# A change to a kernel

A Trainium2 kernel in Tile for eight cores. Each change is traced through the code before it is run; then its result is given, and at the end why.

## The inputs

From the reference program:

~~~python
kernel_name = 'mk_seq_preln_d1_jaxref_r8_d914cf'
_drawn_inputs = setup_float32
def setup_float32(seed: int=0):
    np.random.seed(seed)
    _w = jnp.asarray
    def _L0_attn_setup():
        import jax, jax.numpy as jnp
        import numpy as np
        N_HEADS = 16
        HEAD_DIM = 64
        DIM = 128
        BATCH = 2
        SEQ = 256
        key = jax.random.key(0)
        ks = jax.random.split(key, 6)
        hd = N_HEADS * HEAD_DIM
        scale_in = 1.0 / np.sqrt(DIM)
        scale_out = 1.0 / np.sqrt(hd)
        return {'x': jax.random.normal(ks[0], (BATCH, SEQ, DIM), dtype=jnp.float32), 'Wq': jax.random.normal(ks[1], (DIM, hd), dtype=jnp.float32) * scale_in, 'Wk': jax.random.normal(ks[2], (DIM, hd), dtype=jnp.float32) * scale_in, 'Wv': jax.random.normal(ks[3], (DIM, hd), dtype=jnp.float32) * scale_in, 'Wo': jax.random.normal(ks[4], (hd, DIM), dtype=jnp.float32) * scale_out, 'bo': jnp.zeros((DIM,), dtype=jnp.float32)}
    _L0_attn_in = _L0_attn_setup()
    def _L0_ffn_setup():
        import jax, jax.numpy as jnp
        import numpy as np
        NUM_EXPERTS = 160
        TOP_K = 8
        ROUTED_SCALE = 2.5
        HIDDEN = 128
        INTER = 64
        key = jax.random.key(0)
        ks = jax.random.split(key, 7)
        B, S = (1, 256)
        return {'hidden_states': jax.random.normal(ks[0], (B, S, HIDDEN), dtype=jnp.float32), 'router_w': jax.random.normal(ks[1], (NUM_EXPERTS, HIDDEN), dtype=jnp.float32) * 0.02, 'expert_bias': jnp.zeros((NUM_EXPERTS,), dtype=jnp.float32), 'w_gate': jax.random.normal(ks[2], (NUM_EXPERTS, INTER, HIDDEN), dtype=jnp.float32) * 0.02, 'w_down': jax.random.normal(ks[3], (NUM_EXPERTS, HIDDEN, INTER), dtype=jnp.float32) * 0.02, 'w_gate_shared': jax.random.normal(ks[4], (INTER, HIDDEN), dtype=jnp.float32) * 0.02, 'w_down_shared': jax.random.normal(ks[5], (HIDDEN, INTER), dtype=jnp.float32) * 0.02}
    _L0_ffn_in = _L0_ffn_setup()
    _d = {'L0_attn_x': _L0_attn_in['x'], 'L0_attn_Wq': _L0_attn_in['Wq'], 'L0_attn_Wk': _L0_attn_in['Wk'], 'L0_attn_Wv': _L0_attn_in['Wv'], 'L0_attn_Wo': _L0_attn_in['Wo'], 'L0_attn_bo': _L0_attn_in['bo'], 'L0_ffn_router_w': _L0_ffn_in['router_w'], 'L0_ffn_expert_bias': _L0_ffn_in['expert_bias'], 'L0_ffn_w_gate': _L0_ffn_in['w_gate'], 'L0_ffn_w_down': _L0_ffn_in['w_down'], 'L0_ffn_w_gate_shared': _L0_ffn_in['w_gate_shared'], 'L0_ffn_w_down_shared': _L0_ffn_in['w_down_shared']}
    _x0 = _d['L0_attn_x']
    _d['L0_attn_x'] = jax.random.normal(jax.random.fold_in(jax.random.key(0), 1), (16, 256, 128), dtype=_x0.dtype)
    del _x0
    return _d
def setup_float32(seed=0):
    import zlib
    import numpy as np
    out = dict(_drawn_inputs(seed))
    spreads = {'L0_attn_bo': (0.0, 0.1), 'L0_ffn_expert_bias': (0.0, 0.578)}
    factors = {'L0_ffn_router_w': 3.685,
     'L0_ffn_w_gate': 3.522,
     'L0_ffn_w_down': 3.508,
     'L0_ffn_w_gate_shared': 3.117,
     'L0_ffn_w_down_shared': 3.07}
    for name, (base, spread) in spreads.items():
        noise = np.random.default_rng([zlib.crc32(name.encode()), seed]).standard_normal(out[name].shape)
        drawn = base * np.exp(spread * noise) if base else spread * noise
        out[name] = jnp.asarray(drawn.astype(out[name].dtype))
    for name, factor in factors.items():
        out[name] = (out[name] * factor).astype(out[name].dtype)
    return out
def setup_inputs():
    return {k: jnp.asarray(v).astype(jnp.bfloat16) for k, v in setup_float32(0).items()}
~~~

## The kernel

This version passes the check below. Lines that stand in the diff are not repeated here, as marked.

~~~python
# ... lines 1 to 3 stand in the diff
BF = mybir.dt.bfloat16
F32 = mybir.dt.float32
# ... lines 6 to 11 stand in the diff
        "L0_attn_x": (MESH, None, None),
        "L0_ffn_w_gate": (MESH, None, None),
        "L0_ffn_w_down": (MESH, None, None),
    }
def kernel(tc, ins, outs):
    nc = tc.nc
    x_in = ins["L0_attn_x"]
    out = outs[0]
    NT, NB, H, D, E, NP = 4, 2, 16, 64, 160, 8
    groups = [list(range(8))]
    from contextlib import ExitStack
    ctx = ExitStack()
    with ctx:
# ... lines 25 to 51 stand in the diff
        rw_b = const.tile([32, 128], BF, name="rw_b")
        nc.sync.dma_start(out=rw_a[:], in_=ins["L0_ffn_router_w"][0:128, :])
        nc.sync.dma_start(out=rw_b[:], in_=ins["L0_ffn_router_w"][128:160, :])
        wo = const.tile([128, 8, 128], BF, name="wo")
        nc.sync.dma_start(out=wo[:], in_=ins["L0_attn_Wo"][:, :].rearrange("(k p) d -> p k d", p=128))
        wgs = const.tile([64, 128], BF, name="wgs")
        wds = const.tile([128, 64], BF, name="wds")
        nc.sync.dma_start(out=wgs[:], in_=ins["L0_ffn_w_gate_shared"][:, :])
        nc.sync.dma_start(out=wds[:], in_=ins["L0_ffn_w_down_shared"][:, :])
        eb_b = const.tile([128, E], BF, name="eb_b")
        nc.sync.dma_start(out=eb_b[:], in_=ins["L0_ffn_expert_bias"][:].partition_broadcast(128))
# ... lines 63 to 90 stand in the diff
                    scalar2=rs[:, i : i + 1],
# ... lines 92 to 300 stand in the diff
~~~

## The check

Each version is built for the chip and then run in the instruction-level simulator with its race detector on. The run must end, and the outputs must be finite and agree with the reference within bounds. A version can fail by a data race, a semaphore race, a deadlock, NaN or inf, wrong values, a read of memory that it has not written, or a refusal by the build. The simulator fills memory that was never written with NaN and refuses most reads of bytes that still belong to an earlier tile. Tile gives a tile its slot at its first write; tiles of one tag take their slots in the order in which the code first writes them, while other ready work may be reordered; a deadlock over slots is found when the kernel is built.

## Change 1, to the kernel above

~~~diff
--- before.py
+++ after.py
@@ -1,3 +1,4 @@
+import re
 import concourse.bass as bass
 from concourse import mybir
 from concourse.masks import make_identity
@@ -6,6 +7,23 @@
 ACTF = mybir.ActivationFunctionType
 ALU = mybir.AluOpType
 AX = mybir.AxisListType
+ORDER = """
+xT0 xTc0 xT1 q02 xTc1 k00 q02e k03 k10 k00e k03e q01 k10e k01 q01e q03 k01e q00 q03e k02 A1 k02e q00e v10 A3 E1 v10e v01 k13 wg1 v01e E3 q11
+A7 k13e wg0 wg1e q11e A4 v00 E7 wg0e wd1 wd0 v00e E4 k12 A2 wd0e B1 E2 wd1e A6 B4 N1 q12 E6 N4 A0 q13 q12e v31 E0 A5 k12e v11 q13e v31e B0
+v11e A14 N0 v20 E5 v30 v20e B3 B2 v30e N3 B6 A15 E14 N2 sw N6 T0 E15 swc A11 B7 T0e E11 B5 k11 N7 O0 k11e v21 A10 X0 v21e A13 N5 q10 E10 B11
+La0 T1 N11 E13 B14 A9 q10e B10 E9 Lb0 A12 T1e R0 E12 Rc0 A8 N14 L0 O1 Lg0 E8 N10 B9 G0 Ka0 Th0 B12 Pb0 N9 G1 U0 Kb0 B8 X1 B13 N12 C0 La1 S10
+N13 Ss0 gt0 G2 U1 C0e S20 B15 N8 U2 G3 N15 T2 U3 Lb1 gs0 G4 T2e R1 T3 U4 Rc1 G5 Sx0 T3e L1 S11 G6 U5 Lg1 O3 Ka1 U6 O2 M0 G7 X3 Ss1 X2 Th1 M1
+G8 Pb1 U7 S21 La2 D0 Sx1 D1 U8 M2 G9 La3 gt1 D2 U9 Kb1 gs1 G10 M3 C1 U10 G11 Lb3 C1e D3 U11 M4 G12 Lb2 R3 D4 M5 U12 G13 Rc3 M6 L3 R2 G14 U13
+Rc2 M7 L2 D5 U14 Lg2 D6 Lg3 M8 D7 Th2 Th3 Ka2 D8 Pb3 Pb2 M9 S13 gt2 G15 Ss3 gs2 G16 U15 M10 D9 Ka3 S12 U16 S23 D10 Sx3 G17 M11 Ss2 gt3 G18
+Kb3 U17 M12 S22 C3 gs3 U18 D11 C3e G19 M13 G20 U19 F0 D12 M14 D13 U20 Sx2 M15 G21 D14 Kb2 U21 M16 C2 M17 D15 C2e G22 D16 M18 U22 G23 M19 D17
+U23 G24 D18 U24 G25 D19 U25 G26 F1 M20 U26 G27 D20 M21 U27 G28 M22 D21 U28 G29 M23 D22 U29 M24 G30 D23 M25 U30 G31 M26 D24 U31 G32 M27 D25
+U32 G33 M28 D26 U33 G34 M29 D27 U34 G35 M30 D28 U35 D29 M31 G36 F2 M32 G37 U36 D30 D31 U37 M33 D32 M34 D33 M35 G38 G39 M36 U38 D34 D35 U39
+M37 D36 M38 D37 M39 D38 D39 F3
+"""
+ENG = dict(p.split(":") for p in """
+q00e:D k00e:A q01e:D k01e:A q02e:A k02e:A q03e:D k03e:D v00e:D v01e:D v10e:D v11e:A q10e:D k10e:A q11e:D k11e:D q12e:D k12e:D q13e:A k13e:D
+v20e:D v21e:A v30e:A v31e:D wg0e:D wd0e:D wg1e:A wd1e:D T0e:D C0e:D T1e:D C1e:D T2e:D C2e:D T3e:D C3e:D
+""".split())
 MESH = ("core_a", "core_b", "hbm")
 def input_shard_spec():
     return {
@@ -25,27 +43,25 @@
         const = ctx.enter_context(tc.tile_pool(name="const", bufs=1))
         work = ctx.enter_context(tc.tile_pool(name="work", bufs=2))
         pexp = ctx.enter_context(tc.tile_pool(name="pexp", bufs=5))
-        cbp = ctx.enter_context(tc.tile_pool(name="cbp", bufs=11))
-        moe = ctx.enter_context(tc.tile_pool(name="moe", bufs=4))
+        cbp = ctx.enter_context(tc.tile_pool(name="cbp", bufs=12))
+        moe = ctx.enter_context(tc.tile_pool(name="moe", bufs=3))
         dram = ctx.enter_context(tc.tile_pool(name="dram", bufs=1, space=bass.MemoryType.DRAM))
-        ps2 = ctx.enter_context(tc.tile_pool(name="ps2", bufs=3, space=bass.MemoryType.PSUM))
-        ps1 = ctx.enter_context(tc.tile_pool(name="ps1", bufs=2, space=bass.MemoryType.PSUM))
+        ps2 = ctx.enter_context(tc.tile_pool(name="ps2", bufs=2, space=bass.MemoryType.PSUM))
+        ps1 = ctx.enter_context(tc.tile_pool(name="ps1", bufs=4, space=bass.MemoryType.PSUM))
         x_sb = const.tile([128, NT, 128], BF, name="x_sb")
         nc.sync.dma_start(
             out=x_sb[:].rearrange("p (b t) d -> p b (t d)", b=2), in_=x_in[:, :, :].rearrange("b (p t) d -> p b (t d)", t=2)
         )
-        wg_n = const.tile([128, 10, 128], BF, name="wg_n")
-        nc.scalar.dma_start(
-            out=wg_n[:], in_=ins["L0_ffn_w_gate"][:, :, :].rearrange("(k a) i h -> (a i) k h", a=2)
-        )
-        wd_n = const.tile([128, 20, 64], BF, name="wd_n")
-        nc.sync.dma_start(out=wd_n[:], in_=ins["L0_ffn_w_down"][:, :, :].rearrange("e h i -> h e i"))
         wq = const.tile([128, 1024], BF, name="wq")
         wk = const.tile([128, 1024], BF, name="wk")
         wv = const.tile([128, 1024], BF, name="wv")
         nc.scalar.dma_start(out=wq[:], in_=ins["L0_attn_Wq"][:, :])
         nc.sync.dma_start(out=wk[:], in_=ins["L0_attn_Wk"][:, :])
         nc.scalar.dma_start(out=wv[:], in_=ins["L0_attn_Wv"][:, :])
+        wg_n = const.tile([128, 10, 128], BF, name="wg_n")
+        nc.sync.dma_start(out=wg_n[:], in_=ins["L0_ffn_w_gate"][:, :, :].rearrange("e i h -> (e i) h").rearrange("(p f) h -> p f h", f=10))
+        wd_n = const.tile([128, 20, 64], BF, name="wd_n")
+        nc.sync.dma_start(out=wd_n[:], in_=ins["L0_ffn_w_down"][:, :, :].rearrange("e h i -> h e i"))
         bo_b = const.tile([128, 128], BF, name="bo_b")
         nc.sync.dma_start(out=bo_b[:], in_=ins["L0_attn_bo"][:].partition_broadcast(128))
         rw_a = const.tile([128, 128], BF, name="rw_a")
@@ -63,28 +79,42 @@
         ident = const.tile([128, 128], BF, name="ident")
         make_identity(nc, ident[:])
         mhalf = const.tile([128, NT], F32, name="mhalf")
-        nc.vector.memset(mhalf[:], -0.5)
         warm = const.tile([128, 512], BF, name="warm")
-        nc.vector.memset(warm[:], 0.0)
-        va = const.tile([128, NT, H, 65], BF, name="va")
+        va = [[const.tile([128, 8, 65], BF, name=f"va{t}{h}") for h in range(2)] for t in range(NT)]
         wgsT = const.tile([128, 128], BF, name="wgsT")
         wdsT = const.tile([128, 128], BF, name="wdsT")
-        pwarm = ps2.tile([128, 2, 512], F32, name="pwarm", tag="two")
-        for i in range(10):
-            nc.tensor.matmul(pwarm[:, 0, :], lhsT=warm[:, 0:128], rhs=warm[:], start=True, stop=True)
-        def layernorm(src, dst, n):
-            st = work.tile([128, n, 6], F32, name="ln_st")
-            mv = work.tile([128, n, 2], F32, name="ln_mv")
+        xn = const.tile([128, NT, 128], BF, name="xn")
+        xnT = [const.tile([128, 256], BF, name=f"xnT{b}") for b in range(NB)]
+        wmine = [const.tile([128, 10, 128], BF, name=f"wmine{h}") for h in range(2)]
+        wallg = const.tile([128, 8, 1280], BF, name="wallg")
+        walld = const.tile([128, 8, 1280], BF, name="walld")
+        qT = [[const.tile([128, 2, 256], BF, name=f"qT{b}{h}") for h in range(4)] for b in range(NB)]
+        kT = [[const.tile([128, 2, 256], BF, name=f"kT{b}{h}") for h in range(4)] for b in range(NB)]
+        xb = [const.tile([128, 128], F32, name=f"xb{g}") for g in range(NT)]
+        rwT = const.tile([128, E], BF, name="rwT")
+        x1 = [const.tile([128, 128], F32, name=f"x1{g}") for g in range(NT)]
+        gs = [const.tile([128, 1], F32, name=f"gs{g}") for g in range(NT)]
+        x2T = [const.tile([128, 128], BF, name=f"x2T{g}") for g in range(NT)]
+        rcs = const.tile([128, NT, H], F32, name="rcs")
+        ob = [const.tile([128, 2, 128], BF, name=f"ob{b}") for b in range(NB)]
+        oall = [const.tile([128, 8, 256], BF, name=f"oall{b}") for b in range(NB)]
+        cbq = []
+        st = {}
+        def ln_stats(src, n):
+            stt = work.tile([128, n, 6], F32, name="ln_st", tag="ln_st")
+            mv = work.tile([128, n, 2], F32, name="ln_mv", tag="ln_mv")
             for i in range(n):
-                nc.vector.bn_stats(out=st[:, i, :], in_=src[:, i, :])
+                nc.vector.bn_stats(out=stt[:, i, :], in_=src[:, i, :])
             for i in range(n):
-                nc.vector.bn_aggr(out=mv[:, i, :], in_=st[:, i, :])
-            rs = work.tile([128, n], F32, name="ln_rs")
-            ve = work.tile([128, n], F32, name="ln_ve")
+                nc.vector.bn_aggr(out=mv[:, i, :], in_=stt[:, i, :])
+            ve = work.tile([128, n], F32, name="ln_ve", tag="ln_ve")
             nc.vector.tensor_scalar_add(ve[:], mv[:, :, 1], 1e-5)
+            rs = work.tile([128, n], F32, name="ln_rs", tag="ln_rs")
             nc.gpsimd.tensor_tensor(out=rs[:], in0=ve[:], in1=mhalf[:, 0:n], op=ALU.pow)
+            return mv, rs
+        def ln_apply(src, dst, n, mv, rs, eng=nc.vector):
             for i in range(n):
-                nc.vector.tensor_scalar(
+                eng.tensor_scalar(
                     out=dst[:, i, :],
                     in0=src[:, i, :],
                     scalar1=mv[:, i, 0:1],
@@ -92,209 +122,285 @@
                     op0=ALU.subtract,
                     op1=ALU.mult,
                 )
-        xn = const.tile([128, NT, 128], BF, name="xn")
-        layernorm(x_sb, xn, NT)
-        xnT = const.tile([128, 512], BF, name="xnT")
-        pt = ps1.tile([128, 512], BF, name="pt", tag="one")
-        for i in range(NT):
-            nc.tensor.transpose(pt[:, i * 128 : (i + 1) * 128], xn[:, i, :], ident[:])
-        nc.vector.tensor_copy(xnT[:], pt[:])
-        wmine = const.tile([128, 2, 10, 128], BF, name="wmine")
-        wflat = wmine[:].rearrange("p s k f -> p (s k) f")
-        for k0, k1 in ((0, 8), (8, 10), (10, 18), (18, 20)):
-            pw = ps1.tile([128, 8, 128], BF, name="pw", tag="one")
-            for k in range(k0, k1):
-                src = wg_n[:, k, :] if k < 10 else wd_n[:, 2 * (k - 10) : 2 * (k - 10) + 2, :].rearrange("p a i -> p (a i)")
-                nc.tensor.transpose(pw[:, k - k0, :], src, ident[:])
-            nc.scalar.copy(wflat[:, k0:k1, :], pw[:, 0 : k1 - k0, :])
-        wall = const.tile([128, 8, 2 * 10 * 128], BF, name="wall")
-        mine2 = wmine[:].rearrange("p s k f -> p (s k f)")
-        with tc.collective(replica_groups=groups, shared_outs=[wall[:]], sems=1) as cc:
-            (recv,) = cc.sems
-            inc = cc.remote_dma_broadcast_einops(wall[:], mine2, remote_sem=recv, repeat="R p f -> S p R f")
-            cc.wait_inc(recv, inc, acquire=[wall[:]])
-        def wgT(t):
-            r, k = divmod(t, 10)
-            return wall[:, r, k * 128 : (k + 1) * 128]
-        def wdT(t):
-            r, k = divmod(t, 10)
-            return wall[:, r, 1280 + k * 128 : 1280 + (k + 1) * 128]
-        qT = const.tile([128, NP, 512], BF, name="qT")
-        kT = const.tile([128, NP, 512], BF, name="kT")
-        for g in range(4):
-            for w, dst, eng in ((wq, qT, "a"), (wk, kT, "v")):
-                ps = ps2.tile([128, 2, 512], F32, name="qk", tag="two")
-                for j in range(2):
-                    p = 2 * g + j
-                    nc.tensor.matmul(ps[:, j, :], lhsT=w[:, p * 128 : (p + 1) * 128], rhs=xnT[:], start=True, stop=True)
-                if eng == "a":
-                    nc.scalar.copy(dst[:, 2 * g : 2 * g + 2, :], ps[:])
-                else:
-                    nc.vector.tensor_copy(dst[:, 2 * g : 2 * g + 2, :], ps[:])
-        nc.vector.memset(va[:, :, :, 64:65], 1.0)
-        for t in range(NT):
-            ps = ps2.tile([128, 2, 512], F32, name="vv", tag="two")
+        def evac(n, dst, src):
+            if ENG[n] == "A":
+                nc.scalar.copy(dst, src)
+            else:
+                nc.vector.tensor_copy(dst, src)
+        def xT(b):
+            pt = st["xT", b] = ps1.tile([128, 256], BF, name="pt", tag="one")
+            for i in range(2):
+                nc.tensor.transpose(pt[:, i * 128 : (i + 1) * 128], xn[:, 2 * b + i, :], ident[:])
+        def xTc(b):
+            nc.vector.tensor_copy(xnT[b][:], st.pop(("xT", b))[:])
+        def q(b, u, w=wq, key="q"):
+            ps = st[key, b, u] = ps1.tile([128, 2, 256], F32, name="qk", tag="one")
             for j in range(2):
-                nc.tensor.matmul(
-                    ps[:, j, :], lhsT=xnT[:, t * 128 : (t + 1) * 128], rhs=wv[:, j * 512 : (j + 1) * 512], start=True, stop=True
-                )
-            if t % 2 == 0:
-                nc.scalar.copy(va[:, t, :, 0:64], ps[:].rearrange("p a (h d) -> p (a h) d", d=64))
-            else:
-                nc.vector.tensor_copy(va[:, t, :, 0:64], ps[:].rearrange("p a (h d) -> p (a h) d", d=64))
-        xb = const.tile([128, NT, 128], F32, name="xb")
-        for i in range(NT):
-            nc.vector.tensor_tensor(out=xb[:, i, :], in0=x_sb[:, i, :], in1=bo_b[:], op=ALU.add)
-        rwT = const.tile([128, E], BF, name="rwT")
-        def small_weights():
+                p = 2 * u + j
+                nc.tensor.matmul(ps[:, j, :], lhsT=w[:, p * 128 : (p + 1) * 128], rhs=xnT[b][:], start=True, stop=True)
+        def k(b, u):
+            q(b, u, wk, "k")
+        def qe(b, u):
+            evac(f"q{b}{u}e", qT[b][u][:], st.pop(("q", b, u))[:])
+        def ke(b, u):
+            evac(f"k{b}{u}e", kT[b][u][:], st.pop(("k", b, u))[:])
+        def v(t, h):
+            ps = st["v", t, h] = ps1.tile([128, 512], F32, name="vv", tag="one")
+            tt = t % 2 * 128
+            nc.tensor.matmul(ps[:], lhsT=xnT[t // 2][:, tt : tt + 128], rhs=wv[:, h * 512 : (h + 1) * 512], start=True, stop=True)
+        def ve(t, h):
+            evac(f"v{t}{h}e", va[t][h][:, :, 0:64], st.pop(("v", t, h))[:].rearrange("p (h d) -> p h d", d=64))
+        def wg(h):
+            pw = st["wg", h] = ps1.tile([128, 5, 128], BF, name="pw", tag="one")
+            for i in range(5):
+                nc.tensor.transpose(pw[:, i, :], wg_n[:, 5 * h + i, :], ident[:])
+        def wd(h):
+            pw = st["wd", h] = ps1.tile([128, 5, 128], BF, name="pw", tag="one")
+            for i in range(5):
+                t = 5 * h + i
+                nc.tensor.transpose(pw[:, i, :], wd_n[:, 2 * t : 2 * t + 2, :].rearrange("p a i -> p (a i)"), ident[:])
+        def wge(h):
+            view = wmine[0][:].rearrange("p k f -> p (k f)").rearrange("p (q f) -> p f q", f=10)
+            evac(f"wg{h}e", view[:, 5 * h : 5 * h + 5, :], st.pop(("wg", h))[:])
+            gather("g")
+        def wde(h):
+            evac(f"wd{h}e", wmine[1][:, 5 * h : 5 * h + 5, :], st.pop(("wd", h))[:])
+            gather("d")
+        def gather(which):
+            st["n", which] = st.get(("n", which), 0) + 1
+            for i, (w, dst) in enumerate((("g", wallg), ("d", walld))):
+                if st.get(("n", w)) == 2 and (w == "g" or st.get(("n", "g")) == 3):
+                    st["n", w] = 3
+                    with tc.collective(replica_groups=groups, shared_outs=[dst[:]], sems=1) as cc:
+                        (recv,) = cc.sems
+                        inc = cc.remote_dma_broadcast_einops(
+                            dst[:], wmine[i][:].rearrange("p k f -> p (k f)"), remote_sem=recv, repeat="R p f -> S p R f"
+                        )
+                        cc.wait_inc(recv, inc, acquire=[dst[:]])
+        def sw():
             pr = ps1.tile([128, E], BF, name="pr", tag="one")
             nc.tensor.transpose(pr[:, 0:128], rw_a[:], ident[:])
             nc.tensor.transpose(pr[:, 128:160], rw_b[:], ident[0:32, 0:32])
-            nc.vector.tensor_copy(rwT[:], pr[:])
-            nc.vector.memset(wgsT[:], 0.0)
-            nc.vector.memset(wdsT[:], 0.0)
             pg = ps1.tile([128, 2, 128], BF, name="pg", tag="one")
             nc.tensor.transpose(pg[:, 0, 0:64], wgs[:], ident[0:64, 0:64])
             nc.tensor.transpose(pg[0:64, 1, :], wds[:], ident[:])
+            st["sw"] = pr, pg
+        def swc():
+            pr, pg = st.pop("sw")
+            nc.vector.tensor_copy(rwT[:], pr[:])
             nc.vector.tensor_copy(wgsT[:, 0:64], pg[:, 0, 0:64])
             nc.vector.tensor_copy(wdsT[0:64, :], pg[0:64, 1, :])
-        x1 = const.tile([128, NT, 128], F32, name="x1")
-        x2T = [const.tile([128, 256], BF, name=f"x2T{b}") for b in range(NB)]
-        cb = [[None] * 10 for b in range(NB)]
-        rcs = const.tile([128, NT, H], F32, name="rcs")
-        def attention(b):
-            cs = slice(b * 256, (b + 1) * 256)
-            at = work.tile([128, 2, 1024], BF, name="a_sb", tag="a_sb", bufs=1)
-            for g in range(4):
-                pT = []
+        def A(n):
+            g, u = divmod(n, 4)
+            b, it = divmod(g, 2)
+            ps = st["A", n] = ps2.tile([128, 2, 512], F32, name="s_ji", tag="two")
+            for pp in range(2):
                 for jt in range(2):
-                    ps = ps2.tile([128, 2, 512], F32, name="s_ji", tag="two")
-                    for pp in range(2):
-                        p = 2 * g + pp
-                        for o in range(2):
-                            r = slice(64 * o, 64 * o + 64)
-                            nc.tensor.matmul(
-                                ps[:, o, pp * 256 : (pp + 1) * 256],
-                                lhsT=kT[r, p, b * 256 + jt * 128 : b * 256 + jt * 128 + 128],
-                                rhs=qT[r, p, cs],
-                                start=True,
-                                stop=True,
-                            )
-                    e = pexp.tile([128, 2, 512], BF, name="pT", tag="pT")
-                    nc.scalar.activation(e[:], ps[:], ACTF.Exp, scale=0.125)
-                    pT.append(e)
-                for it in range(2):
-                    po = ps1.tile([128, 4, 65], F32, name="po", tag="one")
-                    for c in range(4):
-                        pp, o = divmod(c, 2)
-                        h = 4 * g + c
-                        for jt in range(2):
-                            nc.tensor.matmul(
-                                po[:, c, :],
-                                lhsT=pT[jt][:, o, pp * 256 + it * 128 : pp * 256 + it * 128 + 128],
-                                rhs=va[:, 2 * b + jt, h, :],
-                                start=(jt == 0),
-                                stop=(jt == 1),
-                            )
-                    rc = rcs[:, 2 * b + it, 4 * g : 4 * g + 4].unsqueeze(2)
-                    nc.vector.reciprocal(rc, po[:, :, 64:65])
-                    nc.vector.tensor_tensor(
-                        out=at[:, it, g * 256 : (g + 1) * 256].rearrange("p (c d) -> p c d", d=64),
-                        in0=po[:, :, 0:64],
-                        in1=rc.to_broadcast([128, 4, 64]),
-                        op=ALU.mult,
+                    for o in range(2):
+                        r = slice(64 * o, 64 * o + 64)
+                        c0 = (2 * pp + jt) * 128
+                        nc.tensor.matmul(
+                            ps[:, o, c0 : c0 + 128],
+                            lhsT=kT[b][u][r, pp, jt * 128 : jt * 128 + 128],
+                            rhs=qT[b][u][r, pp, it * 128 : it * 128 + 128],
+                            start=True,
+                            stop=True,
+                        )
+        def E_(n):
+            e = st["E", n] = pexp.tile([128, 2, 512], BF, name="pT", tag="pT")
+            nc.scalar.activation(e[:], st.pop(("A", n))[:], ACTF.Exp, scale=0.125)
+        def B(n):
+            g, u = divmod(n, 4)
+            b, it = divmod(g, 2)
+            e = st.pop(("E", n))
+            po = st["B", n] = ps1.tile([128, 4, 65], F32, name="po", tag="one")
+            for c in range(4):
+                pp, o = divmod(c, 2)
+                h = 4 * u + c
+                for jt in range(2):
+                    c0 = (2 * pp + jt) * 128
+                    nc.tensor.matmul(
+                        po[:, c, :],
+                        lhsT=e[:, o, c0 : c0 + 128],
+                        rhs=va[2 * b + jt][h // 8][:, h % 8, :],
+                        start=(jt == 0),
+                        stop=(jt == 1),
                     )
-            for it in range(2):
-                aT = work.tile([128, 8, 128], BF, name="aT", tag="aT")
-                pa = ps1.tile([128, 8, 128], BF, name="pa", tag="one")
-                for k in range(8):
-                    nc.tensor.transpose(pa[:, k, :], at[:, it, k * 128 : (k + 1) * 128], ident[:])
-                nc.vector.tensor_copy(aT[:], pa[:])
-                pw_ = ps1.tile([128, 128], F32, name="pwo", tag="one")
-                for k in range(8):
-                    nc.tensor.matmul(pw_[:], lhsT=aT[:, k, :], rhs=wo[:, k, :], start=(k == 0), stop=(k == 7))
-                nc.vector.tensor_tensor(out=x1[:, 2 * b + it, :], in0=pw_[:], in1=xb[:, 2 * b + it, :], op=ALU.add)
-        def router(b):
-            x2 = work.tile([128, 2, 128], BF, name="x2", tag="x2", bufs=2)
-            layernorm(x1[:, 2 * b : 2 * b + 2, :], x2, 2)
-            pt2 = ps1.tile([128, 256], BF, name="pt2", tag="one")
-            for it in range(2):
-                nc.tensor.transpose(pt2[:, it * 128 : (it + 1) * 128], x2[:, it, :], ident[:])
-            nc.vector.tensor_copy(x2T[b][:], pt2[:])
-            pl = ps1.tile([128, 2, E], F32, name="pl", tag="one")
-            for it in range(2):
-                nc.tensor.matmul(pl[:, it, :], lhsT=x2T[b][:, it * 128 : (it + 1) * 128], rhs=rwT[:], start=True, stop=True)
-            lg = work.tile([128, 2, E], F32, name="lg", tag="lg")
-            nc.vector.tensor_tensor(out=lg[:], in0=pl[:], in1=eb_b[:].unsqueeze(1).to_broadcast([128, 2, E]), op=ALU.add)
-            pb = work.tile([128, 2, E], F32, name="pb", tag="pb")
-            nc.scalar.activation(pb[:], lg[:], ACTF.Tanh, scale=0.5)
-            nc.vector.tensor_scalar(out=pb[:], in0=pb[:], scalar1=0.5, scalar2=0.5, op0=ALU.mult, op1=ALU.add)
-            t8 = work.tile([128, 2, 8], F32, name="t8", tag="t8")
-            rep = work.tile([128, 2, E], F32, name="rep", tag="rep")
-            for it in range(2):
-                nc.vector.max(out=t8[:, it, :], in_=pb[:, it, :])
-                nc.vector.match_replace(out=rep[:, it, :], in_to_replace=t8[:, it, :], in_values=pb[:, it, :], imm_value=-1.0)
-            ssum = work.tile([128, 2], F32, name="ssum", tag="ssum")
-            nc.vector.tensor_reduce(out=ssum[:], in_=t8[:], op=ALU.add, axis=AX.X)
-            nc.vector.tensor_scalar(out=ssum[:], in0=ssum[:], scalar1=1e-9, scalar2=0.4, op0=ALU.add, op1=ALU.mult)
-            nc.vector.reciprocal(ssum[:], ssum[:])
-            nc.vector.scalar_tensor_tensor(out=rep[:], in0=rep[:], scalar=0.0, in1=pb[:], op0=ALU.is_lt, op1=ALU.mult)
-            cw = work.tile([128, 2, E], BF, name="cw", tag="cw")
-            nc.vector.tensor_tensor(out=cw[:], in0=rep[:], in1=ssum[:].unsqueeze(2).to_broadcast([128, 2, E]), op=ALU.mult)
-            pc = ps1.tile([80, 2, 256], BF, name="pc", tag="one")
-            for it in range(2):
-                for a in range(2):
-                    nc.tensor.transpose(
-                        pc[:, a, it * 128 : (it + 1) * 128], cw[:, it, :].rearrange("p (k a) -> p a k", a=2)[:, a, :], ident[:]
-                    )
-            cT = work.tile([80, 2, 256], BF, name="cT", tag="cT", bufs=2)
-            nc.vector.tensor_copy(cT[:], pc[:])
-            cd = dram.tile([2, 80, 256], BF, name=f"cd{b}")
-            nc.sync.dma_start(out=cd[:, :, :].rearrange("a k t -> k a t"), in_=cT[:])
-            for q in range(10):
-                cbt = cbp.tile([128, 8, 256], BF, name="cbt", tag="cbt")
-                src = cd[:, q * 8 : (q + 1) * 8, :].rearrange("a k t -> a (k t)").unsqueeze(1).to_broadcast([2, 64, 2048])
+        def N(n):
+            g, u = divmod(n, 4)
+            if ("at", g) not in st:
+                st["at", g] = work.tile([128, 1024], BF, name="a_sb", tag="a_sb", bufs=4)
+            po = st.pop(("B", n))
+            rc = rcs[:, g, 4 * u : 4 * u + 4].unsqueeze(2)
+            nc.vector.reciprocal(rc, po[:, :, 64:65])
+            nc.vector.tensor_tensor(
+                out=st["at", g][:, u * 256 : (u + 1) * 256].rearrange("p (c d) -> p c d", d=64),
+                in0=po[:, :, 0:64],
+                in1=rc.to_broadcast([128, 4, 64]),
+                op=ALU.mult,
+            )
+        def T(g):
+            pa = st["T", g] = ps1.tile([128, 8, 128], BF, name="pa", tag="one")
+            at = st.pop(("at", g))
+            for i in range(8):
+                nc.tensor.transpose(pa[:, i, :], at[:, i * 128 : (i + 1) * 128], ident[:])
+        def Te(g):
+            st["aT", g] = work.tile([128, 8, 128], BF, name="aT", tag="aT")
+            evac(f"T{g}e", st["aT", g][:], st.pop(("T", g))[:])
+        def O(g):
+            aT = st.pop(("aT", g))
+            pw_ = st["O", g] = ps1.tile([128, 128], F32, name="pwo", tag="one")
+            for i in range(8):
+                nc.tensor.matmul(pw_[:], lhsT=aT[:, i, :], rhs=wo[:, i, :], start=(i == 0), stop=(i == 7))
+        def X(g):
+            nc.vector.tensor_tensor(out=x1[g][:], in0=st.pop(("O", g))[:], in1=xb[g][:], op=ALU.add)
+        def La(g):
+            st["ln", g] = ln_stats(x1[g][:].unsqueeze(1), 1)
+        def Lb(g):
+            x2 = st["x2", g] = work.tile([128, 1, 128], BF, name="x2", tag="x2")
+            ln_apply(x1[g][:].unsqueeze(1), x2, 1, *st.pop(("ln", g)))
+        def R(g):
+            pt = st["R", g] = ps1.tile([128, 128], BF, name="pt2", tag="one")
+            nc.tensor.transpose(pt[:], st.pop(("x2", g))[:, 0, :], ident[:])
+        def Rc(g):
+            nc.vector.tensor_copy(x2T[g][:], st.pop(("R", g))[:])
+        def L(g):
+            pl = st["L", g] = ps1.tile([128, E], F32, name="pl", tag="one")
+            nc.tensor.matmul(pl[:], lhsT=x2T[g][:], rhs=rwT[:], start=True, stop=True)
+        def Lg(g):
+            lg = st["lg", g] = work.tile([128, E], F32, name="lg", tag="lg")
+            nc.vector.tensor_tensor(out=lg[:], in0=st.pop(("L", g))[:], in1=eb_b[:], op=ALU.add)
+        def Th(g):
+            th = st["th", g] = work.tile([128, E], F32, name="th", tag="th")
+            nc.scalar.activation(th[:], st["lg", g][:], ACTF.Tanh, scale=0.5)
+        def Pb(g):
+            pb = st["pb", g] = work.tile([128, E], F32, name="pb", tag="pb")
+            nc.scalar.activation(pb[:], st.pop(("th", g))[:], ACTF.Copy, scale=0.5, bias=0.5)
+        def Ka(g):
+            lg = st["lg", g]
+            t8 = st["t8", g] = work.tile([128, 8], F32, name="t8", tag="t8")
+            nc.vector.max(out=t8[:], in_=lg[:])
+            rep = st["rep", g] = work.tile([128, E], F32, name="rep", tag="rep")
+            nc.vector.match_replace(out=rep[:], in_to_replace=t8[:], in_values=lg[:], imm_value=-3.0e38)
+        def Kb(g):
+            cw = st["cw", g] = work.tile([128, 8, 20], BF, name="cw", tag="cw")
+            nc.vector.scalar_tensor_tensor(
+                out=cw[:].rearrange("p k (q a) -> p q k a", a=2),
+                in0=st.pop(("rep", g))[:].rearrange("p (q k a) -> p q k a", k=8, a=2),
+                scalar=-2.9e38,
+                in1=st.pop(("pb", g))[:].rearrange("p (q k a) -> p q k a", k=8, a=2),
+                op0=ALU.is_lt,
+                op1=ALU.mult,
+            )
+        def gt(g):
+            t = st["gt", g] = work.tile([128, 8], F32, name="gtt", tag="gtt")
+            nc.scalar.activation(t[:], st["t8", g][:], ACTF.Tanh, scale=0.5)
+        def gs_(g):
+            t = st.pop(("gt", g))
+            nc.vector.tensor_scalar(out=t[:], in0=t[:], scalar1=0.5, scalar2=0.5, op0=ALU.mult, op1=ALU.add)
+            nc.vector.tensor_reduce(out=gs[g][:], in_=t[:], op=ALU.add, axis=AX.X)
+            nc.vector.tensor_scalar(out=gs[g][:], in0=gs[g][:], scalar1=1e-9, scalar2=0.4, op0=ALU.add, op1=ALU.mult)
+            nc.vector.reciprocal(gs[g][:], gs[g][:])
+        def C(g):
+            cw = st.pop(("cw", g))
+            pc = st["C", g] = ps1.tile([20, 8, 128], BF, name="pc", tag="one")
+            for i in range(8):
+                nc.tensor.transpose(pc[:, i, :], cw[:, i, :], ident[:])
+        def Ce(g):
+            crow = work.tile([20, 8, 128], BF, name="crow", tag="crow")
+            evac(f"C{g}e", crow[:], st.pop(("C", g))[:])
+            pos["pend"] += [(crow, qq) for qq in range(10)]
+            spread()
+        def spread():
+            while pos["pend"] and len(cbq) - pos["m"] < 12:
+                crow, qq = pos["pend"].pop(0)
+                cbt = cbp.tile([128, 8, 128], BF, name="cbt", tag="cbt")
+                src = crow[2 * qq : 2 * qq + 2, :, :].rearrange("a k t -> a (k t)").unsqueeze(1).to_broadcast([2, 64, 1024])
                 nc.sync.dma_start(out=cbt[:].rearrange("p k t -> p (k t)"), in_=src)
-                cb[b][q] = cbt
-        ob = const.tile([128, NT, 128], BF, name="ob")
-        oall = const.tile([128, NB, 8, 256], BF, name="oall")
-        def moe_layer(b):
-            acc = ps1.tile([128, 2, 128], F32, name="acc", tag="one")
-            chunks = [[80]] + [list(range(c, c + 4)) for c in range(0, 80, 4)]
-            for ci, ch in enumerate(chunks):
-                n = len(ch)
-                z = ps2.tile([128, 4, 256], F32, name="z", tag="two")
-                for j, t in enumerate(ch):
-                    nc.tensor.matmul(z[:, j, :], lhsT=(wgT(t) if t < 80 else wgsT[:]), rhs=x2T[b][:], start=True, stop=True)
-                s = moe.tile([128, 4, 256], BF, name="s", tag="s")
-                nc.scalar.activation(s[:, 0:n, :], z[:, 0:n, :], ACTF.Silu)
-                if ch[0] < 80:
-                    hw = moe.tile([128, 4, 256], BF, name="hw", tag="hw")
-                    nc.vector.tensor_tensor(out=hw[:], in0=s[:], in1=cb[b][ch[0] // 8][:, ch[0] % 8 : ch[0] % 8 + 4, :], op=ALU.mult)
-                else:
-                    hw = s
-                for j, t in enumerate(ch):
-                    for it in range(2):
-                        nc.tensor.matmul(
-                            acc[:, it, :],
-                            lhsT=hw[:, j, it * 128 : (it + 1) * 128],
-                            rhs=(wdT(t) if t < 80 else wdsT[:]),
-                            start=(t == 80 and it == 0),
-                            stop=(t == 79 and it == 1),
-                        )
-            nc.vector.tensor_tensor(out=ob[:, 2 * b : 2 * b + 2, :], in0=acc[:], in1=x1[:, 2 * b : 2 * b + 2, :], op=ALU.add)
-            with tc.collective(replica_groups=groups, shared_outs=[oall[:, b]], sems=1) as cc:
+                cbq.append(cbt)
+        def S1(g):
+            z = st["S1", g] = ps1.tile([128, 128], F32, name="zs", tag="one")
+            nc.tensor.matmul(z[:], lhsT=wgsT[:], rhs=x2T[g][:], start=True, stop=True)
+        def Ss(g):
+            s = st["ss", g] = moe.tile([128, 128], BF, name="ss", tag="ss", bufs=2)
+            nc.scalar.activation(s[:], st.pop(("S1", g))[:], ACTF.Silu)
+        def S2(g):
+            ph = st["S2", g] = ps1.tile([128, 128], F32, name="ph", tag="one")
+            nc.tensor.matmul(ph[:], lhsT=st.pop(("ss", g))[:], rhs=wdsT[:], start=True, stop=True)
+        def Sx(g):
+            nc.vector.tensor_tensor(out=x1[g][:], in0=st.pop(("S2", g))[:], in1=x1[g][:], op=ALU.add)
+        def G(i):
+            g, c = divmod(i, 10)
+            z = st["z", i] = ps2.tile([128, 8, 128], F32, name="z", tag="two")
+            for j in range(8):
+                r, kk = divmod(8 * c + j, 10)
+                nc.tensor.matmul(z[:, j, :], lhsT=wallg[:, r, kk * 128 : (kk + 1) * 128], rhs=x2T[g][:], start=True, stop=True)
+        def U(i):
+            s = st["s", i] = moe.tile([128, 8, 128], BF, name="s", tag="s", bufs=12)
+            nc.scalar.activation(s[:], st.pop(("z", i))[:], ACTF.Silu)
+        def M(i):
+            hw = st["hw", i] = moe.tile([128, 8, 128], BF, name="hw", tag="hw")
+            nc.vector.tensor_tensor(out=hw[:], in0=st.pop(("s", i))[:], in1=cbq[i][:], op=ALU.mult)
+            pos["m"] = i + 1
+            spread()
+        def D_(i):
+            g, c = divmod(i, 10)
+            if c == 0:
+                st["acc", g] = ps1.tile([128, 128], F32, name="acc", tag="one")
+            hw = st.pop(("hw", i))
+            for j in range(8):
+                r, kk = divmod(8 * c + j, 10)
+                nc.tensor.matmul(
+                    st["acc", g][:],
+                    lhsT=hw[:, j, :],
+                    rhs=walld[:, r, kk * 128 : (kk + 1) * 128],
+                    start=(c == 0 and j == 0),
+                    stop=(c == 9 and j == 7),
+                )
+        def F(g):
+            b, it = divmod(g, 2)
+            nc.vector.scalar_tensor_tensor(
+                out=ob[b][:, it, :], in0=st.pop(("acc", g))[:], scalar=gs[g][:], in1=x1[g][:], op0=ALU.mult, op1=ALU.add
+            )
+            if it == 0:
+                return
+            with tc.collective(replica_groups=groups, shared_outs=[oall[b][:]], sems=1) as cc:
                 (recv,) = cc.sems
                 inc = cc.remote_dma_broadcast_einops(
-                    oall[:, b], ob[:, 2 * b : 2 * b + 2, :].rearrange("p a f -> p (a f)"), remote_sem=recv, repeat="R p f -> S p R f"
+                    oall[b][:], ob[b][:].rearrange("p a f -> p (a f)"), remote_sem=recv, repeat="R p f -> S p R f"
                 )
-                cc.wait_inc(recv, inc, acquire=[oall[:, b]])
+                cc.wait_inc(recv, inc, acquire=[oall[b][:]])
             dst = out[:, :, :].rearrange("(r b) (p t) d -> b p r (t d)", b=2, t=2)[b]
-            nc.sync.dma_start(out=dst, in_=oall[:, b])
-        attention(0)
-        small_weights()
-        router(0)
-        attention(1)
-        router(1)
-        moe_layer(0)
-        moe_layer(1)
+            nc.sync.dma_start(out=dst, in_=oall[b][:])
+        pos = {"m": 0, "pend": []}
+        stage = {
+            "xT": xT, "xTc": xTc, "q": q, "k": k, "v": v, "qe": qe, "ke": ke, "ve": ve, "wg": wg, "wd": wd, "wge": wge, "wde": wde,
+            "sw": sw, "swc": swc, "A": A, "E": E_, "B": B, "N": N, "T": T, "Te": Te, "O": O, "X": X, "La": La, "Lb": Lb, "R": R,
+            "Rc": Rc, "L": L, "Lg": Lg, "Th": Th, "Pb": Pb, "Ka": Ka, "Kb": Kb, "gt": gt, "gs": gs_, "C": C, "Ce": Ce, "S1": S1,
+            "Ss": Ss, "S2": S2, "Sx": Sx, "G": G, "U": U, "M": M, "D": D_, "F": F,
+        }
+        def run(name):
+            m = re.fullmatch(r"(S[12]|[A-Za-z]+)(\d*)(e?)", name)
+            fn, num, tail = m.groups()
+            args = [int(c) for c in num] if fn in ("q", "k", "v") else [int(num)] if num else []
+            stage[fn + tail](*args)
+        EN = mybir.EngineType
+        with tc.manual_schedule(engines={EN.PE, EN.Activation, EN.DVE}):
+            V, S = nc.vector.tensor_copy, nc.scalar.copy
+            nc.vector.memset(mhalf[:], -0.5)
+            nc.vector.memset(warm[:], 0.0)
+            for t in range(NT):
+                for h in range(2):
+                    nc.vector.memset(va[t][h][:, :, 64:65], 1.0)
+            nc.vector.memset(wgsT[:], 0.0)
+            nc.vector.memset(wdsT[:], 0.0)
+            pwarm = ps2.tile([128, 2, 512], F32, name="pwarm", tag="two")
+            for i in range(9):
+                nc.tensor.matmul(pwarm[:, 0, :], lhsT=warm[:, 0:128], rhs=warm[:], start=True, stop=True)
+            ln = [ln_stats(x_sb[:, 2 * b : 2 * b + 2, :], 2) for b in range(2)]
+            for b in range(2):
+                ln_apply(x_sb[:, 2 * b : 2 * b + 2, :], xn[:, 2 * b : 2 * b + 2, :], 2, *ln[b])
+            for i in range(NT):
+                nc.gpsimd.tensor_tensor(out=xb[i][:], in0=x_sb[:, i, :], in1=bo_b[:], op=ALU.add)
+            for name in ORDER.split():
+                run(name)
~~~

### Trace

1. Hunks in order.
   - `ORDER`, `ENG`, `import re`: a hand-written issue order, and an engine per evacuation.
   - Pools: `cbp` 12, `moe` 3, `ps2` 2 (tag "two"), `ps1` 4 (tag "one").
   - Loads: `wg_n` is now laid out as `(p f)`, f=10.
   - Constants: `va`, `xnT`, `qT`, `kT`, `x1`, `x2T`, `ob` and `oall` are split; `wallg`/`walld` replace `wall`; `cbq` is a flat list.
   - Layernorm is split into stats and apply.
   - Weight gathers become two collectives, with one semaphore each.
   - Attention works per (g,u), with n=4g+u and g a 128-token group.
   - Router works per g; the gate sum moves to `gs[g]`; shared expert goes into `x1[g]`; `crow` is spread from SBUF instead of DRAM.
   - MoE stages G, U, M, D run over i=10g+c; `F` combines.
   - A `manual_schedule` of PE, Activation and DVE runs the names.

2. PSUM space. "two": `[128,2,512]` F32 and `[128,8,128]` F32 are both 4 KiB, 2 banks, times 2 bufs = 4 banks. "one": `pa` is 8×128×2 = 2 KiB, `qk` 2 KiB, `po` 1040 B, all one bank, times 4 = 4 banks. The total of 8 equals the 8 banks of 2 KiB that the Trainium skill's PSUM page gives. It fits.

3. Does tag "two" run out? First trip: pwarm, A1, A3 (pwarm's slot), E1, E3, A7, A4, E7, E4, A2, E2. Never three are open. Later G0, G1, U0, G2, U1, U2, G3, U3, G4, U4, G5: at most two. Each third first write follows an evacuation.

4. Does tag "one" run out? Counts: xT0 1, xTc0 0, xT1 1, q02 2, xTc1 1, k00 2, q02e 1, k03 2, k10 3. Middle: `sw` takes two (3 open), N6 2, T0 3, swc 1. At B8, B13, C0, S10 four are open, and N13 frees one. Late: acc0, S12, S23, D10 (acc1) make 4, Sx3 frees one; then acc0, acc1, S22, C3 make 4 and C3e frees one. F1 precedes D20 and F2 precedes D30. Never five are open.

5. Other tags. `pT` (5): E1, E3, E7, E4, then B1 frees, E2, B4 frees, E6, E0: 5; B0, E5: 5, then B3, B2, B6 free. Slots come from a free pool, so release out of order serves. `hw` (3): M5, M6, M7 are open before D5; M15, M16, M17 before D15. `s` (12): U12 comes after M5. Within bounds.

6. Producers before consumers. A14 is g=3, u=2, b=1: it needs q12e and k12e, both printed earlier. A13 needs q11e and k11e: present. B3 reads `va[0][1]`, `va[1][1]`: v01e and v11e are earlier. B11 reads `va[2][1]`, `va[3][1]`: v21e and v31e are earlier. T0 follows N1, N0, N3, N2. T2 follows N11, N10, N9, N8. Each `x1` update `Sx` follows its `Lb`. No unwritten read appears here; `va` column 64 and the zero halves of `wgsT`/`wdsT` are memset first.

7. Weight layout. `wg_n[p,f]` holds row 10p+f; the transpose gives `pw[h,f,p]`, and `view` `"p (q f) -> p f q"` puts it at column 10q+f, the row number again. Columns 128kk onward are thus expert pair kk. The `gather("g")` call fires at the second `wge`, and "d" at the second `wde`, since `st["n","g"]` is then 3. Correct.

8. Gate arithmetic. Top 8 are taken on `lg` instead of its sigmoid, a monotone change. `match_replace` writes -3.0e38, and `is_lt` -2.9e38 selects the replaced ones, times `pb`. `gs` = 1/(0.4·(sum+1e-9)) is the former factor, applied in `F` to acc alone while the shared part sits in `x1`. Algebra holds. The ACT `Copy` with bias 0.5 takes immediates, which the Trainium skill's ScalarE page gives as scale and bias of an ACTIVATE.

9. Spread operand. `crow[2qq:2qq+2]` has partitions in dim 0, then a step of 0 with count 64: a repeated source. The destination is 128 whole partitions, named once. Expert = 16q+2k+a from `"p (q k a)"`; row 2q+a of `crow`, column k, agrees with tile 8c+j of `G`. Legal and in the right order within a group.

10. Is the order across groups right? `Ce` does `pos["pend"] += [(crow, qq) for qq in range(10)]`, and `spread` pops from the front and does `cbq.append(cbt)`. Position in `cbq` is therefore the order in which `Ce` runs, and no g is kept. `M` reads `cbq[i]` with i=10g+c. `ORDER` has C0e, then C1e, then `C3 gs3 U18 D11 C3e`, and only later `M16 C2 M17 D15 C2e`.

11. By hand. C0e fills cbq[0..9]. At C1e, m=4, so length reaches 16; it reaches 20 at m=8. At C3e, m=13: `len(cbq) - 13 < 12` lets 20..24 be filled from group 3's `crow`. M13 to M17 raise m to 18 and fill 25..29, again from group 3. C2e then puts group 2's ten last, at 30..39 as m rises to 28.

12. Consumers. M20 takes s from G20, which used `x2T[2]`, and multiplies by cbq[20], the gates of group 3. D20..D29 sum into `acc` 2, and F2 scales by `gs[2]` and adds `x1[2]`. M30..M39 pair `x2T[3]` with group 2's gates. Could the names be swapped elsewhere? `G` and `D_` derive g from i directly, `F` takes g itself, and `Kb3`/`C3` use `cw` of g=3. Nothing undoes it.

13. Size. Groups 2 and 3 form the second batch row of each core, half the output. Each token gets another token's eight experts out of 160, with unrelated sigmoids. The input factors raise router and expert weights by about 3.5, so the routed term is no trifle. Everything stays finite.

14. Remaining: `crow` has 2 slots; C3e reuses group 0's after its ten DMAs, and C2e reuses group 1's, all issued by m=8. The final collectives use separate `ob[b]`, `oall[b]`. No hang or race found.

15. Weighing: one fault that is certain on every schedule, the swapped gate blocks of groups 2 and 3; it raises no error, so the comparison with the reference should be what meets it.

Verdict before the run: it gives wrong values (chance of passing: 6 in 100).

### Result

The version was refused by the build.

~~~text
AssertionError: scalar_tensor_tensor: out lowers to [[160, 128], [2, 10], [20, 8], [1, 2]], which has 3 free dimensions of more than one element; the compiler back end takes at most two besides the partition dimension (contiguous dimensions merge: slice or rearrange the operand so that they do, or issue one scalar_tensor_tensor per outer index) (the compiler back end: "ScalarTensorTensor instruction requires 2D or 3D inputs")
~~~

## Trying a fix

The message counts the output of `scalar_tensor_tensor` in `Kb`. `cw` is `[128, 8, 20]`, 160 elements a partition. The view "p k (q a) -> p q k a" gives q step 2 count 10, k step 20 count 8, a step 1 count 2. No neighbouring pair merges, so three free dimensions remain where two are allowed. The inputs are contiguous and merge. The change's permuted `cw` set this off. A repair can keep the permutation with two free dimensions: one instruction per a leaves q and k, and needs two issues instead of eight or ten. No other printed `scalar_tensor_tensor` has this slip: `F` has one free dimension. Steps 10 to 12 found a separate certain fault, C3e before C2e, which this refusal hid. Issuing Kb2, C2, C2e first restores the order of `cbq`.

~~~diff
--- before.py
+++ after.py
@@ -16,5 +16,5 @@
 G8 Pb1 U7 S21 La2 D0 Sx1 D1 U8 M2 G9 La3 gt1 D2 U9 Kb1 gs1 G10 M3 C1 U10 G11 Lb3 C1e D3 U11 M4 G12 Lb2 R3 D4 M5 U12 G13 Rc3 M6 L3 R2 G14 U13
 Rc2 M7 L2 D5 U14 Lg2 D6 Lg3 M8 D7 Th2 Th3 Ka2 D8 Pb3 Pb2 M9 S13 gt2 G15 Ss3 gs2 G16 U15 M10 D9 Ka3 S12 U16 S23 D10 Sx3 G17 M11 Ss2 gt3 G18
-Kb3 U17 M12 S22 C3 gs3 U18 D11 C3e G19 M13 G20 U19 F0 D12 M14 D13 U20 Sx2 M15 G21 D14 Kb2 U21 M16 C2 M17 D15 C2e G22 D16 M18 U22 G23 M19 D17
+Kb2 U17 M12 S22 C2 gs3 U18 D11 C2e G19 M13 G20 U19 F0 D12 M14 D13 U20 Sx2 M15 G21 D14 Kb3 U21 M16 C3 M17 D15 C3e G22 D16 M18 U22 G23 M19 D17
 U23 G24 D18 U24 G25 D19 U25 G26 F1 M20 U26 G27 D20 M21 U27 G28 M22 D21 U28 G29 M23 D22 U29 M24 G30 D23 M25 U30 G31 M26 D24 U31 G32 M27 D25
 U32 G33 M28 D26 U33 G34 M29 D27 U34 G35 M30 D28 U35 D29 M31 G36 F2 M32 G37 U36 D30 D31 U37 M33 D32 M34 D33 M35 G38 G39 M36 U38 D34 D35 U39
@@ -285,12 +285,15 @@
         def Kb(g):
             cw = st["cw", g] = work.tile([128, 8, 20], BF, name="cw", tag="cw")
-            nc.vector.scalar_tensor_tensor(
-                out=cw[:].rearrange("p k (q a) -> p q k a", a=2),
-                in0=st.pop(("rep", g))[:].rearrange("p (q k a) -> p q k a", k=8, a=2),
-                scalar=-2.9e38,
-                in1=st.pop(("pb", g))[:].rearrange("p (q k a) -> p q k a", k=8, a=2),
-                op0=ALU.is_lt,
-                op1=ALU.mult,
-            )
+            rep = st.pop(("rep", g))
+            pb = st.pop(("pb", g))
+            for a in range(2):
+                nc.vector.scalar_tensor_tensor(
+                    out=cw[:].rearrange("p k (q a) -> p q k a", a=2)[:, :, :, a],
+                    in0=rep[:].rearrange("p (q k a) -> p q k a", k=8, a=2)[:, :, :, a],
+                    scalar=-2.9e38,
+                    in1=pb[:].rearrange("p (q k a) -> p q k a", k=8, a=2)[:, :, :, a],
+                    op0=ALU.is_lt,
+                    op1=ALU.mult,
+                )
         def gt(g):
             t = st["gt", g] = work.tile([128, 8], F32, name="gtt", tag="gtt")
~~~

Each output now has q step 2 count 10 and k step 20 count 8, two free dimensions, and the two issues fill all 160 elements of `cw`. Ka2 and Pb2 precede the moved Kb2, and the open counts of tag "one" stay the same. `cbq` then runs through groups 0, 1, 2, 3. The remaining risk is another refusal or race that this early stop hid in the long change; no such fault is found in the code. Chance of passing: 77 in 100.

The patched version passed the check.

The patched version passes, so the build accepts both halves of `Kb` and the outputs agree with the reference; it was not run on a chip. The patch cures the build fault and keeps the permuted `cw`, giving up one wide instruction per group for two. The reordered names cure step 10's fault by the code, but no run tested that hunk alone.

## Why change 1 failed

The rule that decides the case comes from the message: this instruction takes at most two free dimensions of more than one element, after contiguous ones merge. Before the change, `rep` and `pb` were combined in their own contiguous order, and the transposes that followed picked every second expert, so no permuted view reached the instruction.

The second fault has its own rule: a list filled by appending is in the order of the calls, so `cbq[i]` with i=10g+c holds group g's gates only if the `Ce` stages run in the order of g. Before the change `cb[b][q]` kept the gates by batch row, whatever the order.

On a chip. The build refuses this version, so no program exists and nothing reaches a chip.

The trace in hindsight. No step tested the access pattern of the new `Kb` instruction. Step 8 checked its algebra and the immediates of the `Copy`; step 9 used `"p (q k a)"` only to map experts, and called the DMA's operand legal. That the instruction accepts a permuted four-dimensional output was assumed. The message gives the limit; the three dimensions could have been counted from the view before the run.

Steps 10 to 12 found a real defect by the code: `C3e` comes before `C2e` in `ORDER`, and `cbq` kept no group. The patched version issues group 2's gates first. The defect's effect was never run, since the build error comes first. Step 15, which weighed this as the one fault and expected the comparison with the reference to meet it, was therefore wrong: the build refused the version before any value was computed.

To carry over. When a change gives a `scalar_tensor_tensor` a permuted or otherwise non-contiguous view, write each operand's steps and counts, merge what is contiguous, and check that at most two free dimensions of more than one element remain.
